# A change to a kernel

A Trainium2 kernel in raw Bass. Each change is traced through the code before it is run; then its result is given, and at the end why.

## The inputs

From the reference program:

~~~python
kernel_name = 'mk_seq_preln_d1_jaxref_r4_1a1d56'
~~~

The reference program's inputs, by name, type and shape:

~~~text
L0_attn_x: float32 [2, 1024, 512]
L0_attn_w_norm: float32 [512]
L0_attn_W_in: float32 [512, 2048]
L0_attn_conv_w: float32 [4, 1024]
L0_attn_conv_b: float32 [1024]
L0_attn_W_xp: float32 [1024, 160]
L0_attn_W_dt: float32 [128, 1024]
L0_attn_b_dt: float32 [1024]
L0_attn_A_log: float32 [1024, 16]
L0_attn_D: float32 [1024]
L0_attn_W_out: float32 [1024, 512]
L0_ffn_norm_w: float32 [512]
L0_ffn_router_w: float32 [32, 512]
L0_ffn_w1: float32 [32, 512, 512]
L0_ffn_w2: float32 [32, 256, 512]
L0_ffn_sg: float32 [512, 512]
L0_ffn_su: float32 [512, 512]
L0_ffn_sd: float32 [512, 512]
~~~

## The kernel

This version passes the check below. Parts that the changes do not touch are left out, as marked.

~~~python
from contextlib import ExitStack
import numpy as np
import concourse.bass as bass
from concourse import mybir
ALU = mybir.AluOpType
ACT = mybir.ActivationFunctionType
AX = mybir.AxisListType
F32 = mybir.dt.float32
F16 = mybir.dt.float16
I32 = mybir.dt.int32
U32 = mybir.dt.uint32
P = 128
NB, LEN, DM = 2, 1024, 512
T = NB * LEN
TT = T // P
DI, NS, DR, KW = 1024, 16, 128, 4
KC = DM // P
DC = DI // P
SEG = 512
# ... lines 20 to 24 left out
E, FI, TOPK = 32, 256, 4
ROW = DM + E
FC = FI // P
SH = 512
NT = T * TOPK // P + E
RING = 4
FREE_FROM = 18048
PASS = 4
EPS_LN, EPS_RMS_A, EPS_RMS_F = 1e-5, 1e-5, 1e-6
EXP_TABLES = "natural_log_exp_and_others"
class Chain:
    def __init__(self, eng, sem, base=0):
        self.eng, self.sem, self.base, self.n = eng, sem, base, 0
    def add(self, ins):
        ins.then_inc(self.sem, 1)
        self.n += 1
    def settle(self):
        self.eng.wait_ge(self.sem, self.base + self.n)
class Memory:
    def __init__(self, nc, offset):
        self.nc, self.free, self.home = nc, offset, {}
    def size(self, shape, dt):
        n = 2 if dt == F16 else 4
        for extent in shape[1:]:
            n *= extent
        return (n + 31) // 32 * 32
    def new(self, name, shape, dt=F32):
        self.home[name] = self.free
        self.free += self.size(shape, dt)
        return self.nc.alloc_sbuf_tensor_at(name, shape, dt, offset=self.home[name])
    def over(self, name, first, shape, dt=F32, skip=0):
        self.home[name] = self.home[first] + skip
        return self.nc.alloc_sbuf_tensor_at(name, shape, dt, offset=self.home[name])
def constants(nc, c, ctx, dram):
    sb = lambda name, shape, dt=F32: ctx.enter_context(nc.sbuf_tensor(name, shape, dt))
    c.ident, c.ones, c.tri = sb("ident", [P, P]), sb("ones", [P, P]), sb("tri", [P, P])
    made = ctx.enter_context(nc.semaphore("const_made"))
    with nc.Block() as block:
        @block.gpsimd
        def _(eng):
            eng.memset(c.ident[:], 0.0).then_inc(made, 1)
            eng.memset(c.ones[:], 1.0).then_inc(made, 1)
            eng.wait_ge(made, 2)
            eng.affine_select(out=c.ident[:], in_=c.ident[:], compare_op=ALU.not_equal, fill=1.0, base=0,
                              pattern=[[-1, P]], channel_multiplier=1).then_inc(made, 1)
            eng.affine_select(out=c.tri[:], in_=c.ones[:], compare_op=ALU.is_gt, fill=0.0, base=0,
                              pattern=[[1, P]], channel_multiplier=-1).then_inc(made, 1)
            eng.wait_ge(made, 4)
def front(nc, c, dram):
    ctx = ExitStack()
    with ctx:
        def sem(name):
            return ctx.enter_context(nc.semaphore(name))
        bank = [ctx.enter_context(nc.psum_tensor(f"bank{i}", [P, SEG], F32)) for i in range(8)]
        da, du_ps, y_ps, work = bank[0:4], bank[4], bank[5], bank[6:8]
        mem = Memory(nc, FREE_FROM)
        new, over = mem.new, mem.over
        h = new("h", [P, NQ, Q, SEG])
        b_rep, c_rep = new("b_rep", [P, NS, SEG]), new("c_rep", [P, NS, SEG])
# ... lines 84 to 102 left out
        c.base = over("base", "h", [P, TT, DM])
        c.norm_f = new("norm_w_f", [P, KC])
        w_r = new("w_router", [P, KC, E])
        w_g, w_u = over("w_sg", "xnT", [P, KC, SH]), over("w_su", "xnT", [P, KC, SH], skip=KC * SH * 4)
        w_d = over("w_sd", "w_in", [P, SH // P, DM])
        flT = over("flat_T", "b_rep", [P, TT, KC, P])
        flat = over("flat_rows", "xa", [P, 2 * ST, DM])
        gs, act = over("gate_silu", "delta", [P, 2, SH]), over("act_shared", "zs", [P, 2, SH])
        actT = over("act_shared_T", "spl", [P, 2, SH // P, P])
        blank = over("blank_row", "w_out", [P, ROW])
        eps_f = new("eps_f", [P, 1])
        f_st6, f_mv = new("f_st6", [P, NSEG, ST, 6]), new("f_mv", [P, NSEG, ST, 2])
        f_lnv, f_rvar, f_ms = new("f_lnv", [P, ST]), new("f_rvar", [P, ST]), new("f_ms", [P, ST])
        f_rstd, f_rrms, f_nmean = new("f_rstd", [P, NSEG, ST]), new("f_rrms", [P, ST]), new("f_nmean", [P, ST])
        f_scale, f_bias = new("f_scale", [P, NSEG, ST]), new("f_bias", [P, NSEG, ST])
# ... lines 118 to 125 stand in the diff
            placed_at[0] += mem.size(shape, dt)
            assert placed_at[0] <= mem.size([P, 2, DC, SEG], F32)
            return tensor
        c.slot_token = inside("slot_token", [P, NT + RING])
        c.tile_ring, c.tile_need = inside("tile_ring", [1, NT], I32), inside("tile_need", [1, NT], I32)
        c.expert_end = inside("expert_end", [1, E], I32)
        c.rows_sent = inside("rows_sent", [1, 1], I32)
        c.tile_wait = inside("tile_wait", [1, NT], I32)
        c.pass_live = inside("pass_live", [1, NT // PASS + 2], I32)
        mx, sm = inside("mx", [P, TT]), inside("sm", [P, TT])
        prob = inside("prob", [P, TT, E])
        top = inside("top", [P, TT, 8])
        top_i = inside("top_i", [P, TT, 8], U32)
        idx = inside("idx", [P, TT, TOPK])
        dest = inside("dest", [P, TT, TOPK])
        wfull = inside("wfull", [P, TT, E])
        trash, miss = inside("trash", [P, 1]), inside("miss", [P, NT])
        oh = inside("oh", [P, TOPK, TT, E])
        mask, cum = inside("mask", [P, TT, E]), inside("cum", [P, TT + 1, E])
        cnt, nt, end, zero = inside("cnt", [P, E]), inside("nt", [P, E]), inside("end", [P, E]), inside("zero", [P, E])
        off = inside("off", [P, E])
        NM = T // P
        posn, hit = inside("posn", [P, TT, E]), inside("hit", [P, TT, E])
        cmp = over("cmp", "hit", [P, E, NM])
        lo_i, hi_i = inside("lo_i", [P, TT * TOPK], I32), inside("hi_i", [P, TT * TOPK], I32)
        dest_i = inside("dest_i", [P, TT * TOPK], I32)
        lo, hi = inside("lo", [P, TT * TOPK]), inside("hi", [P, TT * TOPK])
        iota_i, iota = inside("iota_i", [P, P], I32), inside("iota", [P, P])
        tok_i, tok, tok1 = inside("tok_i", [P, TT], I32), inside("tok", [P, TT]), inside("tok1", [P, TT])
        thr_i, thr = inside("thr_i", [P, NM], I32), inside("thr", [P, NM])
        assert T <= 2048
        iota_h = inside("iota_h", [P, P], F16)
        ecmp, etile = inside("ecmp", [P, E]), inside("etile", [P, 1])
        eprev, same = inside("eprev", [P, 1]), inside("same", [P, 1])
        pair_i, pair_f = inside("pair_i", [1, NT], I32), inside("pair_f", [1, NT])
        wait_f = inside("wait_f", [1, NT])
# ... lines 162 to 167 left out
        gu_ps = [(bank[0], bank[1]), (bank[2], bank[3])]
        LISTED = E + 2 * NT
        names = ("const_ready small_loaded aneg_ready diag_ready xp_loaded out_loaded stat_done mv_chain mv_ready ln_chain "
                 "rvar_ready ms_ready rrms_ready scales_ready pool_chain xn_ready tap_done "
                 "conv_chain xs_ready bcd_written sp_chain sp_ready delta_ready "
                 "du_made du_ready bq_made b3_made da_ready scan_done state_saved weighed cmul_done y_summed gate_done "
                 "xr_ready").split()
        S = {n: sem("m_" + n) for n in names}
# ... lines 176 to 181 left out
        xb_loaded = [sem(f"m_xb_loaded{u}") for u in range(2)]
        x1_stored = [sem(f"m_x1_stored{u}") for u in range(2)]
        work_full = [sem(f"m_work_full{u}") for u in range(2)]
# ... lines 185 to 193 stand in the diff
        small = [(norm_w[:], dram.w_norm), (a_neg[:], dram.a_log), (conv_w[:], dram.conv_w),
                 (conv_b[:], dram.conv_b), (b_dt[:], dram.b_dt), (d_skip[:], dram.d_skip),
                 (c.norm_f[:], dram.norm_w), (w_r[:], dram.router_w)]
        shared = [(w_g[:], dram.sg), (w_u[:], dram.su), (w_d[:], dram.sd)]
# ... lines 198 to 245 left out
            gaps[3].insert(0, ("dt", (g + 2) // DC, g + 2, 0))
            return [[it for it in gap if 0 <= it[1] < NSEG] for gap in gaps]
        opening = [("turn", 0, i, 0) for i in range(ST)] + [("in", 0, j, 0) for j in range(DC)]
# ... lines 249 to 267 stand in the diff
        for it in opening + [it for g in range(LAST + 1) for gap in gap_items(g) for it in gap] + closing:
            key = it[:3]
            if it[0] in UNBANKED:
# ... lines 271 to 279 left out
        def filled(eng, kind, s, i):
            u, n = where[kind, s, i]
# ... lines 282 to 286 left out
        def gap_of(g, gap, kind, half=0):
# ... lines 288 to 292 left out
        with nc.Block() as block:
            @block.sync
            def _(eng):
                def load_in(n):
# ... lines 297 to 300 left out
                    eng.dma_start(w_in[:, n % 2], dram.w_in_x[n % DC]).then_inc(in_loaded[n % 2], 16)
                def load_res(g):
# ... lines 303 to 306 left out
                    eng.dma_start(w_res[:, g % 2], dram.w_in_res[g % DC]).then_inc(res_loaded[g % 2], 16)
                def load_dt(g):
# ... lines 309 to 312 left out
                    eng.dma_start(w_dt[:, g % 2], dram.w_dt[g % DC]).then_inc(dt_loaded[g % 2], 16)
                def load_xa(kind, s, i):
# ... lines 315 to 323 left out
                    eng.dma_start(xa[:, n % 2], dram.x[s * ST + i]).then_inc(xa_loaded[n % 2], 16)
                def load_xb(s, i):
                    n = s * ST + i
                    after(eng, x1_stored[n % 2], 16 * (n // 2))
                    eng.dma_start(xb[:, n % 2], dram.x[n]).then_inc(xb_loaded[n % 2], 16)
                def store_x1(s, i):
                    n = s * ST + i
                    read(eng, "out", s, i)
                    eng.dma_start(dram.x1[n], xb[:, n % 2]).then_inc(x1_stored[n % 2], 16)
# ... lines 333 to 359 left out
                for i in range(ST):
                    eng.dma_start(h[:, 0, i, :], dram.x[i]).then_inc(x_loaded[0], 16)
# ... lines 362 to 365 left out
                for i in range(ST):
                    eng.dma_start(h[:, 1, i, :], dram.x[ST + i]).then_inc(x_loaded[1], 16)
                load_xa("turn", 1, 0)
                load_xa("turn", 1, 1)
                eng.dma_start(w_xp[:], dram.w_xp).then_inc(S["xp_loaded"], 16)
# ... lines 371 to 374 left out
                    load_res(g)
                write_bc(0)
                for q in range(NQ):
                    load_b(0, q)
                    load_c(0, q)
                eng.wait_ge(F["blank_made"], 1)
                eng.dma_start(dram.flat[T:T + P, :], blank[:]).then_inc(F["blank_stored"], 16)
                eng.dma_start(dram.out[TT], blank[:, 0:DM]).then_inc(F["blank_stored"], 16)
                eng.wait_ge(F["blank_stored"], 32)
                eng.dma_start(w_out[:], dram.w_out).then_inc(S["out_loaded"], 16)
                load_in(DC)
                load_in(DC + 1)
                load_dt(2)
                for g in range(LAST + 1):
                    s, d = divmod(g, DC)
# ... lines 390 to 425 left out
                def load_x1(q):
# ... lines 427 to 429 left out
                    eng.dma_start(c.base[:, q * ST:(q + 1) * ST, :], dram.x1_seg[q]).then_inc(f_loaded[q], 16)
                def reload_xb(i):
                    filled(eng, "out", NSEG - 1, i - 2)
                    n = (NSEG - 1) * ST + i
                    eng.dma_start(xb[:, n % 2], dram.x[n]).then_inc(xb_loaded[n % 2], 16)
                def store_flat(g):
                    eng.wait_ge(F["flat_ready"], (g + 1) * ST)
                    a = g % 2 * ST
                    eng.dma_start(dram.flat_seg[g], flat[:, a:a + ST, :]).then_inc(flat_stored[g % 2], 16)
                def load_w1(e):
                    eng.wait_ge(S["cmul_done"], LAST * NQ + e + 1)
                    eng.dma_start(c.w1r[:, e], dram.w1[e]).then_inc(c.w_landed[e], 16)
                def store_base(i):
                    read(eng, "dn", 0, i)
                    eng.dma_start(dram.out[i], c.base[:, i, :]).then_inc(c.base_stored, 16)
# ... lines 445 to 459 left out
                for e in range(RING):
                    eng.dma_start(c.w2r[:, e], dram.w2[e]).then_inc(c.w_landed[e], 16)
                store_flat(3)
                for i in range(3):
                    store_base(i)
                eng.wait_ge(F["weights_ready"], 1)
                eng.dma_start(dram.flat_w, wfull[:]).then_inc(c.weights_stored, 16)
                for i in range(3, TT):
                    store_base(i)
            @block.scalar
            def _(eng):
                eng.preload_act_table_set(EXP_TABLES)
# ... lines 472 to 479 left out
                def root_mean(s):
                    eng.wait_ge(S["ms_ready"], s + 1)
                    after(eng, S["scales_ready"], s)
# ... lines 483 to 485 left out
                def normed(s, i):
                    if s >= NSEG:
                        return
                    eng.wait_ge(S["scales_ready"], s + 1)
# ... lines 490 to 629 left out
                def last_out(i):
                    ps, taken = filled(eng, "out", NSEG - 1, i)
                    eng.activation(c.base[:, (NSEG - 1) * ST + i, :], ps[:], ACT.Copy).then_inc(taken, 1)
# ... lines 633 to 639 left out
                def flat_root(g):
                    eng.wait_ge(F["ms_ready"], g + 1)
                    after(eng, F["scales_ready"], g)
# ... lines 643 to 645 left out
                def flat_row(t):
                    g, i = divmod(t, ST)
                    eng.wait_ge(F["scales_ready"], g + 1)
                    if g >= 2:
                        eng.wait_ge(flat_stored[g % 2], 16 * (g // 2))
                        filled(eng, "ft", 0, t - 2 * ST)
                    eng.activation(flat[:, t % (2 * ST), :], c.base[:, t, :], ACT.Identity, scale=f_scale[:, g, i:i + 1],
                                   bias=f_bias[:, g, i:i + 1]).then_inc(F["flat_ready"], 1)
                def base_row(t):
                    g, i = divmod(t, ST)
                    eng.wait_ge(F["flat_ready"], t + 1)
# ... lines 657 to 663 stand in the diff
                    ps, taken = filled(eng, "at", 0, i)
                    if i >= 2:
                        filled(eng, "dn", 0, i - 2)
# ... lines 667 to 696 left out
                eng.activation(prob[:], prob[:], ACT.Exp).then_inc(F["exp_done"], 1)
# ... lines 698 to 705 left out
            def _(eng):
# ... lines 707 to 751 left out
                def spread(g, q):
# ... lines 753 to 761 left out
                    eng.tensor_tensor(h[:, q, a:b], du_ps[:].unsqueeze(1).to_broadcast([P, b - a, SEG]),
                                      b_rep[:, Q * q + a:Q * q + b, :], ALU.mult).then_inc(S["bq_made"], 1)
# ... lines 764 to 772 left out
                def gate(g):
                    if g < 0:
                        return
                    s, d = divmod(g, DC)
                    x = xs[:, s % 2, d, :]
                    eng.wait_ge(S["y_summed"], g * NQ + NQ)
                    read(eng, "z", s, g)
                    eng.tensor_tensor(x, y_ps[:], zs[:, g % 2], ALU.mult).then_inc(S["gate_done"], 1)
# ... lines 781 to 808 left out
                def flat_stat(t):
# ... lines 810 to 814 left out
                    eng.bn_stats(f_st6[:, g, i, :], c.base[:, t, :]).then_inc(F["stat"], 1)
# ... lines 816 to 820 left out
                def flat_turned(t):
                    ps, taken = filled(eng, "ft", 0, t)
                    eng.tensor_tensor(flT[:, t], ps[:].rearrange("p (k t) -> p k t", k=KC),
# ... lines 824 to 829 stand in the diff
                def add(i):
                    ps, taken = filled(eng, "dn", 0, i)
                    eng.wait_ge(F["base_made"], i + 1)
                    eng.tensor_tensor(c.base[:, i, :], c.base[:, i, :], ps[:], ALU.add).then_inc(taken, 1)
                ch = Chain(eng, F["chain"])
                row = lambda ap, n: ap.unsqueeze(2).to_broadcast([P, ap.shape[1], n])
                def route_scores():
                    eng.wait_ge(F["logits_done"], 1)
                    logits = logit_ps[:].rearrange("p (t e) -> p t e", t=TT)
                    ch.add(eng.tensor_reduce(mx[:], logits, AX.X, ALU.max))
                    ch.settle()
                    eng.tensor_tensor(prob[:], logits, row(mx[:], E), ALU.subtract).then_inc(F["max_ready"], 1)
                    eng.wait_ge(F["iota_made"], 3)
                    for a, b in ((iota, iota_i), (iota_h, iota_i), (tok, tok_i), (thr, thr_i)):
                        ch.add(eng.tensor_copy(a[:], b[:]))
                    ch.add(eng.memset(zero[:], 0.0))
                    ch.add(eng.memset(cum[:, 0, :], 0.0))
                    ch.add(eng.memset(c.slot_token[:, NT:], 0.0))
                    eng.wait_ge(F["exp_done"], 1)
                    ch.add(eng.tensor_reduce(sm[:], prob[:], AX.X, ALU.add))
# ... lines 850 to 852 left out
                    ch.add(eng.tensor_tensor(prob[:], prob[:], row(sm[:], E), ALU.mult))
                    ch.settle()
                    for t in range(TT):
                        ch.add(eng.max(top[:, t, :], prob[:, t, :]))
                    ch.settle()
                def route_ids():
                    for t in range(TT):
                        ch.add(eng.max_index(top_i[:, t, :], top[:, t, :], prob[:, t, :]))
# ... lines 861 to 865 left out
                def route_mask():
                    ex = iota[:, 0:E].unsqueeze(1).to_broadcast([P, TT, E])
                    for k in range(TOPK):
                        ch.add(eng.tensor_tensor(oh[:, k], ex, row(idx[:, :, k], E), ALU.is_equal))
                    ch.settle()
                    ch.add(eng.tensor_tensor(mask[:], oh[:, 0], oh[:, 1], ALU.add))
                    ch.add(eng.tensor_tensor(hit[:], oh[:, 2], oh[:, 3], ALU.add))
                    ch.settle()
                    ch.add(eng.tensor_tensor(mask[:], mask[:], hit[:], ALU.add))
                    for t in range(TT):
                        ch.settle()
                        ch.add(eng.tensor_tensor(cum[:, t + 1, :], cum[:, t, :], mask[:, t, :], ALU.add))
                    ch.settle()
                    eng.memset(hit[:], 0.0).then_inc(F["mask_ready"], 1)
                def route_counts():
                    ch.add(eng.tensor_tensor(prob[:], prob[:], row(sm[:], E), ALU.mult))
                    ch.settle()
                    eng.tensor_tensor(wfull[:], prob[:], mask[:], ALU.mult).then_inc(F["weights_ready"], 1)
                    ch.add(eng.tensor_scalar(trash[:], tok[:, 0:1], float(T + 1), None, ALU.add))
                    ch.add(eng.tensor_scalar(tok1[:], tok[:], 1.0, None, ALU.add))
                    eng.wait_ge(F["counted"], 1)
                    ch.add(eng.tensor_copy(cnt[:], count_ps[:, 0:E]))
                    ch.settle()
                    ch.add(eng.tensor_tensor(cmp[:], row(cnt[:], NM), thr[:].unsqueeze(1).to_broadcast([P, E, NM]), ALU.is_gt))
                    ch.settle()
# ... lines 891 to 896 left out
                    ch.add(eng.tensor_tensor(off[:], end[:], nt[:], ALU.subtract))
                    ch.add(eng.tensor_scalar(ecmp[:], end[:], tok[:, 0:1], None, ALU.is_le))
                    ch.settle()
# ... lines 900 to 912 stand in the diff
                    ch.add(eng.tensor_scalar(pair_i[:], pair_i[:], 254, None, ALU.bitwise_and))
                    ch.settle()
                    ch.add(eng.tensor_copy(pair_f[:], pair_i[:]))
                    ch.add(eng.tensor_scalar(off[:], off[:], float(P), None, ALU.mult))
                    ch.settle()
                def route_places():
                    ch.add(eng.tensor_tensor(posn[:], rank_ps[:].rearrange("p (t e) -> p t e", t=TT),
                                             off[:].unsqueeze(1).to_broadcast([P, TT, E]), ALU.add))
# ... lines 921 to 926 left out
                def route_tables():
# ... lines 928 to 941 left out
                    ch.add(eng.scalar_tensor_tensor(wait_f[:], count_ps[0:1, E + NT:E + 2 * NT], -16.0, pair_f[:],
# ... lines 943 to 954 left out
                    ch.add(eng.tensor_scalar(c.rows_sent[:], passes[:], float(16 * PASS // 2), None, ALU.mult))
                    ch.add(eng.tensor_scalar(c.tile_ring[:], c.tile_ring[:], RING - 1, None, ALU.bitwise_and))
                def route_hot(t):
                    if t >= HOT:
                        eng.wait_ge(F["placed"], t - HOT + 1)
                    for k in range(TOPK):
                        n = t * TOPK + k
                        eng.tensor_scalar(oh_lo[:, t % HOT, k], iota_h[:], lo[:, n:n + 1], None, ALU.is_equal)\
                            .then_inc(F["hot_ready"], 1)
                        eng.tensor_scalar(oh_hi[:, t % HOT, k], iota_h[:, 0:NT], hi[:, n:n + 1], tok1[:, t:t + 1],
                                          ALU.is_equal, ALU.mult).then_inc(F["hot_ready"], 1)
                def route_list():
                    eng.wait_ge(F["placed"], TT)
                    slots = count_ps[:, LISTED:LISTED + NT]
                    ch.add(eng.tensor_scalar(miss[:], slots, 0.0, trash[:], ALU.is_equal, ALU.mult))
                    ch.settle()
                    ch.add(eng.scalar_tensor_tensor(c.slot_token[:, 0:NT], slots, -1.0, miss[:], ALU.add, ALU.add))
                    ch.settle()
                    for u in range(PASS):
                        eng.tensor_copy(c.which[:, u:u + 1], c.slot_token[:, u:u + 1]).then_inc(F["which_ready"], 1)
                def route(i):
                    if i == 0:
                        route_mask()
                    elif i == 1:
                        route_counts()
                    elif i == 2:
                        route_places()
                    elif i == 3:
                        route_tables()
                    elif i < 8:
# ... lines 985 to 1006 left out
                mult(0)
                route_ids()
# ... lines 1009 to 1014 stand in the diff
            def _(eng):
                eng.memset(eps_ln[:], EPS_LN)
# ... lines 1017 to 1019 left out
                eng.memset(blank[:], 0.0).then_inc(F["blank_made"], 1)
# ... lines 1021 to 1026 left out
                def scales(s):
# ... lines 1028 to 1035 left out
                    eng.tensor_tensor(n_bias[:, s, :], nmean[:], n_scale[:, s, :], ALU.mult).then_inc(S["scales_ready"], 1)
# ... lines 1037 to 1044 left out
                def spread(g, q):
# ... lines 1046 to 1053 left out
                    eng.tensor_tensor(h[:, q, a:b], du[:].unsqueeze(1).to_broadcast([P, b - a, SEG]),
                                      b_rep[:, Q * q + a:Q * q + b, :], ALU.mult).then_inc(S["b3_made"], 1)
# ... lines 1056 to 1094 left out
                def flat_scales(g):
# ... lines 1096 to 1101 left out
                    eng.tensor_tensor(f_bias[:, g, :], f_nmean[:], f_scale[:, g, :], ALU.mult).then_inc(F["scales_ready"], 1)
                for g in range(NSEG):
                    flat_square(g)
                    flat_scales(g)
                filled(eng, "out", NSEG - 1, ST - 1)
                eng.iota(iota_i[:], pattern=[[1, P]], base=0, channel_multiplier=0).then_inc(F["iota_made"], 1)
                eng.iota(tok_i[:], pattern=[[P, TT]], base=0, channel_multiplier=1).then_inc(F["iota_made"], 1)
                eng.iota(thr_i[:], pattern=[[P, NM]], base=0, channel_multiplier=0).then_inc(F["iota_made"], 1)
                eng.sem_inc(c.held_done, 1)
                for u in range(2):
                    eng.wait_ge(flat_stored[u], 32)
                filled(eng, "ft", 0, TT - 1)
                eng.wait_ge(c.weights_stored, 16)
                for u in range(PASS):
                    eng.wait_ge(F["which_ready"], u + 1)
                    eng.wait_ge(c.held_done, u + 1)
                    eng.tensor_tensor(c.held[:], c.ones[:, 0:1], c.ones[:, 0:1], ALU.mult).then_inc(c.held_done, 1)
                    eng.indirect_dma_start(out=c.xg[:, u, :], out_offset=None, in_=dram.flat,
                                           in_offset=bass.IndirectOffsetOnAxis(ap=c.which[:, u:u + 1], axis=0))\
                        .then_inc(c.gathered[u], 16)
            @block.tensor
            def _(eng):
# ... lines 1124 to 1127 left out
                def run(it):
                    kind, s, i, half = it
# ... lines 1130 to 1164 left out
                    elif kind == "out":
                        eng.wait_ge(S["out_loaded"], 16)
                        eng.wait_ge(S["gate_done"], s * DC + (half + 1) * (DC // 2))
                        for d in range(half * DC // 2, (half + 1) * DC // 2):
                            eng.matmul(out[:], xs[:, s % 2, d, i * P:(i + 1) * P], w_out[:, d, :], start=(d == 0), stop=False)
                        if half:
                            n = s * ST + i
                            eng.wait_ge(S["xr_ready"], n + 1)
                            eng.matmul(out[:], c.ident[:], xb[:, n % 2], start=False, stop=True).then_inc(work_full[u], 1)
# ... lines 1174 to 1180 left out
                    elif kind == "dt":
# ... lines 1182 to 1184 left out
                    elif kind == "ft":
                        eng.wait_ge(F["flat_ready"], i + 1)
                        for k in range(KC):
                            ins = eng.transpose(out[:, k * P:(k + 1) * P], flat[:, i % (2 * ST), k * P:(k + 1) * P], c.ident[:])
                        ins.then_inc(work_full[u], 1)
                    elif kind == "lg":
                        eng.wait_ge(S["small_loaded"], NSM)
                        read(eng, "ft", 0, i)
                        for k in range(KC):
                            ins = eng.matmul(logit_ps[:, i * E:(i + 1) * E], flT[:, i, k, :], w_r[:, k, :],
# ... lines 1195 to 1208 stand in the diff
                            ins = eng.transpose(out[:, k * P:(k + 1) * P], act[:, i % 2, k * P:(k + 1) * P], c.ident[:])
                        ins.then_inc(work_full[u], 1)
                    elif kind == "dn":
                        read(eng, "at", 0, i)
# ... lines 1213 to 1215 left out
                    elif kind == "rt" and i == 1:
                        eng.wait_ge(F["mask_ready"], 1)
                        eng.matmul(rank_ps[:], c.tri[:], mask[:].rearrange("p t e -> p (t e)"), start=True, stop=False)
                        eng.matmul(rank_ps[:], c.ones[:], cum[:, 0:TT, :].rearrange("p t e -> p (t e)"), start=False, stop=True)
                        eng.matmul(count_ps[:, 0:E], c.ones[:], cum[:, TT, :], start=True, stop=True).then_inc(F["counted"], 1)
                    elif kind == "rt" and i == 2:
                        eng.wait_ge(F["tiles_ready"], 2)
# ... lines 1223 to 1225 left out
                    elif kind == "rt" and 5 <= i < 5 + TT // HOT:
                        for t in range((i - 5) * HOT, (i - 4) * HOT):
# ... lines 1228 to 1232 left out
                            ins.then_inc(F["placed"], 1)
# ... lines 1234 to 1254 left out
def experts(nc, c, dram):
    ctx = ExitStack()
    with ctx:
        U = PASS
# ... lines 1259 to 1262 left out
        which, held, gathered, xg = c.which, c.held, c.gathered, c.xg
        mem = Memory(nc, c.late)
        sb = mem.new
# ... lines 1266 to 1272 stand in the diff
        y = sb("y", [P, U, DM])
        names = ("which_ready xT_done xT_ready h_done silu_done act_ready aT_done aT_ready y_done y_ready "
                 "expert_ready share_ready sent").split()
        S = {n: ctx.enter_context(nc.semaphore("e_" + n)) for n in names}
# ... lines 1277 to 1279 left out
        def tiles(eng, body):
            with eng.Fori(0, NT // U) as r:
                with eng.If(live(eng, r + 1) > 0):
                    for p in range(0, U, 2):
                        body(r, p)
        with nc.Block() as block:
            @block.sync
            def _(eng):
                for e in range(RING - 1):
                    eng.wait_ge(c.w_landed[e], 32)
                    eng.sem_inc(S["expert_ready"], 1)
                with eng.Fori(0, E // RING - 1) as r:
                    for u in range(RING):
# ... lines 1293 to 1295 left out
                        eng.dma_start(c.w1r[:, u], dram.w1[ds].rearrange("a p k n -> (a p) k n")).then_inc(c.w_landed[u], 16)
                        eng.dma_start(c.w2r[:, u], dram.w2[ds].rearrange("a p k n -> (a p) k n")).then_inc(c.w_landed[u], 16)
                        prev = (u - 1) % RING
                        eng.wait_ge(c.w_landed[prev], r * 32 + (32 if u == 0 else 64))
                        eng.sem_inc(S["expert_ready"], 1)
                eng.wait_ge(c.w_landed[RING - 1], E // RING * 32)
                eng.sem_inc(S["expert_ready"], 1)
            @block.gpsimd
            def _(eng):
                eng.sem_inc(S["sent"], U)
                def gather(r, u):
                    eng.wait_ge(S["xT_done"], r * U + (u + 1))
                    eng.wait_ge(S["which_ready"], r * U + (u + 1))
                    eng.wait_ge(c.held_done, r * U + (u + 1))
                    eng.tensor_tensor(held[:], c.ones[:, 0:1], c.ones[:, 0:1], ALU.mult).then_inc(c.held_done, 1)
                    eng.indirect_dma_start(out=xg[:, u, :], out_offset=None, in_=dram.flat,
                                           in_offset=bass.IndirectOffsetOnAxis(ap=which[:, u:u + 1], axis=0))\
                        .then_inc(gathered[u], 16)
                def scatter(r, u):
                    j = r * U + u
                    eng.wait_ge(S["y_ready"], j + (1 + 2))
                    if not (isinstance(j, int) and j < 2):
                        eng.wait_ge(added[u % 2], r * (8 * U) + u // 2 * 16)
                    if not (isinstance(j, int) and j == 0):
                        eng.wait_ge(added[1 - u % 2],
                                    eng.value_load(c.tile_wait[0:1, bass.ds(j, 1)], min_val=16, max_val=8 * NT))
                    eng.wait_ge(S["sent"], j + U)
# ... lines 1323 to 1352 left out
            def _(eng):
                eng.sem_inc(S["aT_ready"], 2)
                def pair(r, p):
                    for i in (0, 1):
                        j = r * U + (p + i)
                        eng.wait_ge(S["h_done"], j + 1)
                        eng.wait_ge(S["act_ready"], j + 1)
                        eng.activation(gs[:, i], h_ps[i][:, 0:FI], ACT.Silu).then_inc(S["silu_done"], 1)
                    for i in (0, 1):
                        j = r * U + (p + i)
                        eng.wait_ge(S["aT_done"], j + (1 + 2))
                        eng.activation(aT[:, i], aT_ps[i][:, 0:FI].rearrange("p (k t) -> p k t", k=FC), ACT.Copy)\
                            .then_inc(S["aT_ready"], 1)
                tiles(eng, pair)
            @block.vector
# ... lines 1368 to 1374 stand in the diff
                    eng.tensor_tensor(xT[:, i], xT_ps[i][:].rearrange("p (k t) -> p k t", k=KC),
                                      c.norm_f[:].unsqueeze(2).to_broadcast([P, KC, P]), ALU.mult).then_inc(S["xT_ready"], 1)
                def pair(r, p):
                    for i in (0, 1):
                        j = r * U + (p + i)
                        eng.wait_ge(S["silu_done"], j + 1)
                        eng.wait_ge(S["aT_done"], j + 1)
                        eng.tensor_tensor(act[:, i], gs[:, i], h_ps[i][:, FI:2 * FI], ALU.mult).then_inc(S["act_ready"], 1)
                    for i in (0, 1):
                        rows_out(r * U + (p + i + 2), i)
                    for i in (0, 1):
                        j = r * U + (p + i)
                        need = eng.value_load(c.tile_need[0:1, bass.ds(j, 1)], min_val=1, max_val=E)
                        eng.wait_ge(gathered[p + i], r * 16 + 16)
                        eng.tensor_scalar(share[:, p + i:p + i + 1], xg[:, p + i, bass.ds(need + (DM - 1), 1)], 0.0, None,
                                          ALU.add).then_inc(S["share_ready"], 1)
                        eng.tensor_scalar(which[:, p + i:p + i + 1], c.slot_token[:, bass.ds(r * U + (p + i + U), 1)], 0.0, None,
                                          ALU.add).then_inc(S["which_ready"], 1)
                    for i in (0, 1):
                        j = r * U + (p + i)
                        eng.wait_ge(S["y_done"], j + 2)
                        eng.wait_ge(S["share_ready"], j + 1)
                        eng.wait_ge(S["sent"], j + 3)
# ... lines 1398 to 1409 stand in the diff
                    eng.wait_ge(gathered[p + i], pass_ * 16 + 16)
                    eng.wait_ge(S["xT_ready"], j + 1)
                    for k in range(KC):
                        ins = eng.transpose(xT_ps[i][:, k * P:(k + 1) * P], xg[:, p + i, k * P:(k + 1) * P], c.ident[:])
                    ins.then_inc(S["xT_done"], 1)
                def pair(r, p):
                    ring = []
                    for i in (0, 1):
                        j = r * U + (p + i)
                        ring.append(eng.value_load(c.tile_ring[0:1, bass.ds(j, 1)], min_val=0, max_val=RING - 1))
                        need = eng.value_load(c.tile_need[0:1, bass.ds(j, 1)], min_val=1, max_val=E)
                        eng.wait_ge(S["expert_ready"], need)
                        eng.wait_ge(S["xT_ready"], j + (1 + 2))
                        eng.wait_ge(S["act_ready"], j + 1)
# ... lines 1424 to 1427 left out
                    for i in (0, 1):
                        rows_in(r * U + (p + i + 2), (p + 2) % U, i, r + (p + 2) // U)
                    for i in (0, 1):
                        j = r * U + (p + i)
                        eng.wait_ge(S["act_ready"], j + (1 + 2))
                        eng.wait_ge(S["aT_ready"], j + 1)
                        for k in range(FC):
                            ins = eng.transpose(aT_ps[i][:, k * P:(k + 1) * P], act[:, i, k * P:(k + 1) * P], c.ident[:])
                        ins.then_inc(S["aT_done"], 1)
                    for i in (0, 1):
                        j = r * U + (p + i)
                        eng.wait_ge(S["aT_ready"], j + (1 + 2))
                        eng.wait_ge(S["y_ready"], j + 1)
                        for k in range(FC):
# ... lines 1442 to 1449 stand in the diff
        pass
    c = Shared()
    with ExitStack() as ctx:
        constants(nc, c, ctx, dram)
        c.w_landed = [ctx.enter_context(nc.semaphore(f"w_landed{u}")) for u in range(RING)]
        c.gathered = [ctx.enter_context(nc.semaphore(f"e_gathered{u}")) for u in range(PASS)]
        c.held_done = ctx.enter_context(nc.semaphore("e_held"))
        c.base_stored = ctx.enter_context(nc.semaphore("base_stored"))
        c.weights_stored = ctx.enter_context(nc.semaphore("weights_stored"))
        front(nc, c, dram)
        experts(nc, c, dram)
class Dram:
    pass
def tensors(nc, arrays):
    def given(name):
        a = arrays[name]
        return nc.dram_tensor("in_" + name, a.shape, mybir.dt.from_np(a.dtype), kind="ExternalInput").ap()
# ... lines 1467 to 1470 left out
    d.b_dt, d.d_skip, d.a_log = given("b_dt"), given("d_skip"), given("a_log")
    d.w_xp, d.w_dt, d.w_out = given("w_xp"), given("w_dt"), given("w_out")
    d.norm_w, d.router_w = given("norm_w"), given("router_w")
    d.sg, d.su, d.sd = given("sg"), given("su"), given("sd")
    d.w1, d.w2 = given("w1"), given("w2")
    d.bcd = nc.dram_tensor("bcd", (NB * HALVES, 2 * NS, SEG), F32, kind="Internal").ap()
    d.out = nc.dram_tensor("out", (TT + 1, P, DM), F32, kind="ExternalOutput").ap()
    d.out_rows = d.out.rearrange("t p n -> (t p) n")
    d.x1 = nc.dram_tensor("x1", (TT, P, DM), F32, kind="Internal").ap()
    d.flat = nc.dram_tensor("flat", (T + P, ROW), F32, kind="Internal").ap()
    d.flat_seg = d.flat[0:T, 0:DM].rearrange("(s t p) n -> s p t n", t=ST, p=P)
    d.flat_w = d.flat[0:T, DM:ROW].rearrange("(t p) e -> p t e", p=P)
    d.x_seg = d.x.rearrange("(s t) p n -> s p t n", t=ST)
    d.x1_seg = d.x1.rearrange("(s t) p n -> s p t n", t=ST)
    return d
def kernel(**inputs):
    import concourse.bacc as bacc
    from concourse.bass_utils import run_bass_kernel_spmd as run
    g = {k: np.asarray(v) for k, v in inputs.items()}
# ... lines 1490 to 1492 left out
    w_in = a("W_in").reshape(KC, P, 2, DC, P)
    arrays = {
        "x": cont(a("x").reshape(TT, P, DM)),
# ... lines 1496 to 1511 left out
    dram = tensors(nc, arrays)
# ... lines 1513 to 1515 left out
~~~

## The check

Each version is built for the chip and then run in the instruction-level simulator with its race detector on. The run must end, and the outputs must be finite and agree with the reference within bounds. A version can fail by a data race, a semaphore race, a deadlock, NaN or inf, wrong values, a read of memory that it has not written, or a refusal by the build. The simulator fills memory that was never written with NaN and refuses most reads of bytes that still belong to an earlier tile. The race detector takes semaphore waits and drains, with what follows from them, as order. Queue order serves between TensorE's matmuls and transposes, except in the row-tile case below; on another engine it does not order a compute instruction's write after an earlier compute instruction's read, whatever the distance. It also counts as data races, when nothing orders them, two engines on one PSUM bank and 32-partition quadrant, reads included; two matmuls from different row tiles of one tiling mode into one bank and quadrant; and two Pool instructions in which different Q7 cores both read or both write the same 16 partitions, the cores being counted from each operand's start partition. A wait on an engine's compute instruction covers its earlier compute instructions. Most reads of SBUF or PSUM bytes last written under another tensor's name are refused, padding included.

## Change 1, to the kernel above

~~~diff
--- before.py
+++ after.py
@@ -118,8 +118,9 @@
         fr_scale, fr_bias = new("fr_scale", [P, NSEG, ST]), new("fr_bias", [P, NSEG, ST])
         c.w1r, c.w2r = over("w1_ring", "c_rep", [P, RING, KC, 2 * FI]), over("w2_ring", "w_out", [P, RING, FC, DM])
         c.xg = over("xg", "xa", [P, PASS, ROW])
+        c.xT = over("xT", "b_rep", [P, 2, KC, P])
         c.which, c.held = new("which", [P, PASS], I32), new("held", [P, 1])
-        c.late = mem.home["b_rep"]
+        c.late = mem.home["b_rep"] + mem.size([P, 2, KC, P], F32)
         placed_at = [0]
         def inside(name, shape, dt=F32):
             tensor = mem.over(name, "xs", shape, dt, skip=placed_at[0])
@@ -185,9 +186,9 @@
         work_free = [sem(f"m_work_free{u}") for u in range(2)]
         x_loaded = [sem(f"m_x_loaded{u}") for u in range(2)]
         f_names = ("blank_made blank_stored shared_loaded stat mv_ready ln_chain rvar_ready ms_ready rrms_ready pool_chain "
-                   "scales_ready flat_ready base_made logits_done gu_done silu_done act_ready "
+                   "scales_ready flat_ready base_made logits_done gate_done up_done silu_done act_ready "
                    "iota_made chain max_ready exp_done mask_ready weights_ready counted tiles_ready tiles_turned hot_ready "
-                   "placed which_ready").split()
+                   "placed which_ready xt_done").split()
         F = {n: sem("f_" + n) for n in f_names}
         f_loaded = [sem(f"f_loaded{q}") for q in range(NSEG - 1)]
         flat_stored = [sem(f"f_flat_stored{u}") for u in range(2)]
@@ -249,19 +250,21 @@
         opening += [("bc", 0, 0, 0), ("bc", 0, 0, 1), ("dtr", 0, 0, 0), ("dtr", 0, 0, 1), ("turn", 1, 0, 0)]
         opening += [("dt", 0, 0, 0), ("z", 0, 0, 0), ("dt", 0, 1, 0)]
         HALVED = ("out", "dtr", "bc")
-        UNBANKED = ("lg", "gu", "rt")
+        UNBANKED = ("lg", "gate", "up", "xt", "rt")
         def closing_items():
             last = lambda i, half: ("out", NSEG - 1, i, half)
-            ft, lg, gu = (lambda t: ("ft", 0, t, 0)), (lambda t: ("lg", 0, t, 0)), (lambda i: ("gu", 0, i, 0))
+            ft, lg, xt = (lambda t: ("ft", 0, t, 0)), (lambda t: ("lg", 0, t, 0)), (lambda u: ("xt", 0, u, 0))
+            gate, up = (lambda i: ("gate", 0, i, 0)), (lambda i: ("up", 0, i, 0))
             at, dn, rt = (lambda i: ("at", 0, i, 0)), (lambda i: ("dn", 0, i, 0)), (lambda i: ("rt", 0, i, 0))
             items = [last(0, 0), last(0, 1), last(1, 0), ft(0), last(1, 1), ft(1), last(2, 0), ft(2), lg(0), last(2, 1),
                      ft(3), lg(1), last(3, 0), ft(4), lg(2), ft(5), last(3, 1), ft(6), lg(3), ft(7)]
             for t in range(4, 8):
                 items += [lg(t), ft(t + 4)]
             items += [lg(t) for t in range(8, 12)]
-            items += [gu(0), ft(12), ft(13), lg(12), ft(14), lg(13), ft(15), lg(14), lg(15)]
+            items += [gate(0), up(0), ft(12), ft(13), lg(12), ft(14), lg(13), ft(15), lg(14), lg(15)]
             for i in range(TT):
-                items += ([gu(i + 1)] if i + 1 < TT else []) + [at(i), dn(i), rt(i)]
+                items += [gate(i + 1), at(i), up(i + 1)] if i + 1 < TT else [at(i), xt(0), xt(1)]
+                items += [dn(i), rt(i)]
             return items
         closing = closing_items()
         where, uses, held, turn = {}, [0, 0], None, 0
@@ -657,7 +660,7 @@
                     x = c.base[:, t, :]
                     eng.activation(x, x, ACT.Identity, scale=fr_scale[:, g, i:i + 1], bias=fr_bias[:, g, i:i + 1])                        .then_inc(F["base_made"], 1)
                 def silu_gate(i):
-                    eng.wait_ge(F["gu_done"], i + 1)
+                    eng.wait_ge(F["gate_done"], i + 1)
                     after(eng, F["act_ready"], i - 1)
                     eng.activation(gs[:, i % 2], gu_ps[i % 2][0][:], ACT.Silu).then_inc(F["silu_done"], 1)
                 def act_turned(i):
@@ -824,6 +827,7 @@
                                       c.norm_f[:].unsqueeze(2).to_broadcast([P, KC, P]), ALU.mult).then_inc(taken, 1)
                 def mult(i):
                     eng.wait_ge(F["silu_done"], i + 1)
+                    eng.wait_ge(F["up_done"], i + 1)
                     if i >= 2:
                         filled(eng, "at", 0, i - 2)
                     eng.tensor_tensor(act[:, i % 2], gs[:, i % 2], gu_ps[i % 2][1][:], ALU.mult).then_inc(F["act_ready"], 1)
@@ -900,13 +904,13 @@
                     ch.add(eng.tensor_reduce(etile[:], ecmp[:], AX.X, ALU.add))
                     ch.settle()
                     ch.add(eng.tensor_scalar(ecmp[:], end[:], tok[:, 0:1], None, ALU.is_lt))
-                    ch.add(eng.tensor_scalar(same[:], etile[:], float(E), None, ALU.is_lt))
+                    ch.add(eng.tensor_scalar(same[:], etile[:], float(E), None, ALU.is_ge))
                     ch.settle()
                     ch.add(eng.tensor_reduce(eprev[:], ecmp[:], AX.X, ALU.add))
                     ch.settle()
                     ch.add(eng.tensor_tensor(eprev[:], eprev[:], etile[:], ALU.is_equal))
                     ch.settle()
-                    eng.tensor_tensor(same[:], same[:], eprev[:], ALU.mult).then_inc(F["tiles_ready"], 1)
+                    eng.tensor_tensor(same[:], same[:], eprev[:], ALU.max).then_inc(F["tiles_ready"], 1)
                     eng.tensor_scalar(etile[:], etile[:], float(E - 1), None, ALU.min).then_inc(F["tiles_ready"], 1)
                     ch.add(eng.tensor_scalar(pair_i[:], iota_i[0:1, 0:NT], 1, None, ALU.add))
                     ch.settle()
@@ -1009,6 +1013,11 @@
                 for i in range(TT):
                     if i + 1 < TT:
                         mult(i + 1)
+                    if i == TT - 1:
+                        for u in (0, 1):
+                            eng.wait_ge(F["xt_done"], u + 1)
+                            eng.tensor_tensor(c.xT[:, u], gu_ps[0][u][:].rearrange("p (k t) -> p k t", k=KC),
+                                              c.norm_f[:].unsqueeze(2).to_broadcast([P, KC, P]), ALU.mult)
                     add(i)
                     route(i)
             @block.gpsimd
@@ -1195,14 +1204,20 @@
                                              start=(k == 0), stop=(k == KC - 1))
                         if i == TT - 1:
                             ins.then_inc(F["logits_done"], 1)
-                    elif kind == "gu":
+                    elif kind in ("gate", "up"):
                         eng.wait_ge(F["shared_loaded"], 16 * len(shared))
                         read(eng, "ft", 0, i)
                         after(eng, F["act_ready"], i - 1)
-                        for w, to in ((w_g, gu_ps[i % 2][0]), (w_u, gu_ps[i % 2][1])):
-                            for k in range(KC):
-                                ins = eng.matmul(to[:], flT[:, i, k, :], w[:, k, :], start=(k == 0), stop=(k == KC - 1))
-                        ins.then_inc(F["gu_done"], 1)
+                        w, to, made = {"gate": (w_g, gu_ps[i % 2][0], "gate_done"), "up": (w_u, gu_ps[i % 2][1], "up_done")}[kind]
+                        for k in range(KC):
+                            ins = eng.matmul(to[:], flT[:, i, k, :], w[:, k, :], start=(k == 0), stop=(k == KC - 1))
+                        ins.then_inc(F[made], 1)
+                    elif kind == "xt":
+                        eng.wait_ge(c.gathered[i], 16)
+                        eng.wait_ge(F["act_ready"], TT - 1)
+                        for k in range(KC):
+                            ins = eng.transpose(gu_ps[0][i][:, k * P:(k + 1) * P], c.xg[:, i, k * P:(k + 1) * P], c.ident[:])
+                        ins.then_inc(F["xt_done"], 1)
                     elif kind == "at":
                         eng.wait_ge(F["act_ready"], i + 1)
                         for k in range(SH // P):
@@ -1266,7 +1281,7 @@
         into = sb("into", [P, U], I32)
         share = sb("share", [P, U])
         sent = sb("sent", [P, 1])
-        xT = sb("xT", [P, 2, KC, P])
+        xT = c.xT
         gs = sb("gs", [P, 2, FI])
         act = sb("act", [P, 2, FI])
         aT = sb("aT", [P, 2, FC, P])
@@ -1368,7 +1383,7 @@
             def _(eng):
                 eng.sem_inc(S["act_ready"], 2)
                 eng.sem_inc(S["y_ready"], 2)
-                eng.sem_inc(S["xT_ready"], 2)
+                eng.sem_inc(S["xT_ready"], 2 + 2)
                 eng.sem_inc(S["which_ready"], U)
                 def rows_out(j, i):
                     eng.wait_ge(S["xT_done"], j + (1 + U))
@@ -1398,12 +1413,10 @@
                         eng.tensor_scalar(into[:, p + i:p + i + 1], c.slot_token[:, bass.ds(j, 1)], 0.0, None, ALU.add)
                         eng.tensor_scalar(y[:, p + i, :], y_ps[i][:], share[:, p + i:p + i + 1], None, ALU.mult)\
                             .then_inc(S["y_ready"], 1)
-                for i in (0, 1):
-                    rows_out(i, i)
                 tiles(eng, pair)
             @block.tensor
             def _(eng):
-                eng.sem_inc(S["xT_done"], U)
+                eng.sem_inc(S["xT_done"], U + 2)
                 eng.sem_inc(S["aT_done"], 2)
                 eng.sem_inc(S["y_done"], 1)
                 def rows_in(j, p, i, pass_):
@@ -1442,8 +1455,6 @@
                             ins = eng.matmul(y_ps[i][:], aT[:, i, k, :], c.w2r[:, bass.ds(ring[i], 1), k, :].rearrange("p a n -> p (a n)"),
                                              start=(k == 0), stop=(k == FC - 1))
                         ins.then_inc(S["y_done"], 1)
-                for i in (0, 1):
-                    rows_in(i, 0, i, 0)
                 tiles(eng, pair)
 def build(nc, dram):
     class Shared:
~~~

### Trace

1. The diff, hunk by hunk.
 - H1: `c.xT` [P,2,KC,P] placed over `b_rep`; `c.late` moves up by its size.
 - H2: `gu_done` becomes `gate_done` and `up_done`; `xt_done` is new.
 - H3: items `gu` become `gate` and `up`; `up(i+1)` goes after `at(i)`; `xt(0)`, `xt(1)` come before `dn(15)`.
 - H4, H5: `silu_gate` waits on `gate_done`; `mult` also waits on `up_done`.
 - H6: `same` becomes `is_ge E`, combined by `max` instead of `is_lt E` combined by `mult`.
 - H7: Vector writes `c.xT` from `gu_ps[0][u]` at i = 15.
 - H8: TensorE code for gate, up and xt.
 - H9: experts use `c.xT`.
 - H10, H11, H12: `xT_ready` starts at 4, `xT_done` at 6, and the prologue `rows_out` and `rows_in` calls go.

2. H1 bytes. xT is 2*4*128*4 = 4096 bytes. `flat_T` on the same base is 16*4*128*4 = 32768, so xT covers `flT[:, 0:2]`. Experts then need 4096 + 96 (into, share, sent) + 3*2048 (gs, act, aT) + 8192 (y) = 18528 for the printed tensors. That stays under the 32768 of `b_rep`, so `w1_ring` over `c_rep` is untouched. The old layout had the same sum.

3. Does the xT write race with reads of `flT[:, 0:2]`? Those readers are lg(0), lg(1), gate/up(0) and gate/up(1) on TensorE, all issued before xt(0). Vector waits `F["xt_done"], u + 1`, and a wait on an engine's compute instruction covers its earlier compute instructions. gate/up(15) read `flT[:, 15]`, outside the 4096 bytes. Vector's own older write of flT is ordered through `read(eng, "ft", 0, i)` and then `xt_done`. Closed.

4. The gate/up split. gate(i) and up(i) wait act_ready i-1, which is mult(i-2), the previous user of `gu_ps[i % 2]`; its silu preceded that mult. For i = 2: act_ready 1, mult(0) finished. silu_gate(i) reads the gate bank after gate_done i+1 while `up` writes the other bank, so there is no bank pair. mult(i) waits both silu_done and up_done i+1. Trip 15: banks 2 and 3, act_ready 14. Good.

5. Does the moved `up` close a cycle? TensorE at i = 0: gate(1), at(0), up(1), dn(0), rt(0). at(0) needs mult(0), which needs up(0), issued earlier. Vector then runs mult(1), add(0), route(0); mult(1) needs up(1), which stands behind at(0) only. dn(0) needs ScalarE to have turned at(0), which needs no later Vector work. At i = 1, rt(1) waits mask_ready from route(0), and route(1) waits `counted` from rt(1) after add(1). The order of banked items is still at, dn, so the bank alternation stands. No cycle.

6. xt(0) and xt(1). They write banks 0 and 1, last read by silu(14) and mult(14). The wait `act_ready >= TT - 1` = 15 is mult(14). Each source slot is covered by `gathered[i] >= 16`. The gathers need `which_ready`, `weights_stored`, `flat_stored` and `ft(15)`. weights_stored follows store_base(0..2), hence add(0..2), all before i = 15. route_list's call stands in omitted lines; it waits placed TT, whose matmuls are at rt(5) onward, `5 + TT // HOT` with HOT not shown. Nothing printed in the gather chain needs dn(15) or add(15). Four 128-column transposes fill each bank of 512, and 512 columns of xg are data. The Vector op has one PSUM input and one SBUF input, legal.

7. The xT writes carry no increment. Who orders them before the experts read? They precede add(15), whose `taken` increment the sync engine waits in store_base(15) through `read(eng, "dn", 0, 15)`. That covers the two writes before the block ends, and the handover between blocks carries the rest of the routing state as well. The same chain covers Vector's reads of banks 0 and 1. All 4096 bytes are written under the name xT before the first read.

8. Expert counters. Previously, after the prologue: xT_done 4+2 = 6, xT_ready 2+2 = 4. Now they start at these values. Tile 0: TensorE needs xT_ready 3, met. rows_in(2) needs 3, met; it raises xT_done to 7, and rows_out(2) waits 2+1+4 = 7. A refill of xg slot 0 for tile 4 waits xT_done 5, met by 6; the slot's transpose ended in the front block. Second pass: rows_in(4) waits gathered[0] 32. The removed waits on gathered 16 are now in xt. Counts agree.

9. H6. etile(t) counts experts with end <= t, eprev(t) those with end < t, i.e. the expert of tile t-1. `wait_f` takes `same` times -16, so same = 1 lowers `tile_wait` by one DMA. scatter(j) then no longer waits for scatter j-1, only for j-2 through `added[u % 2]`. Between tiles of one expert this is sound: their tokens differ and only an expert's last tile has missing slots.

10. What changes for tiles past the last expert, etile = E? Before: (E < E) = 0, product 0, full wait. Now: (E >= E) = 1, max 1, reduced wait. Do such tiles scatter? `tiles` runs all four tiles of a live pass, and `rows_sent` counts 16*PASS/2 per pass and parity. With N live tiles and N mod 4 not 0, tiles N up to the end of the pass are empty and run.

11. Where do they write? `miss` gives `trash` = tok + T + 1, less 1, so partition p goes to row T + p of `out_rows`. An empty tile hits all of T..T+127. Tile N-1 is normally a partly filled last tile and hits T + p for its missing slots. Example N = 82: tile 82 (u = 2) waits added[0] for tile 80; for added[1] the full value covering tile 81 is 8*82 = 656 (pair 82) and now 640. So tile 81 may be in flight. Tile 83 likewise does not wait for 82, and both name the same 128 rows.

12. Does another wait cover it? `y_ready` concerns the data, and `sent >= j + U` counts j earlier sends; its increment and the scatter call stand in the omitted lines 1323 to 1352. The printed waits on `added` are the completion waits, and a separate relaxed one would be pointless if `sent` meant completion. The Trainium skill's DMA page says an accumulating DMA beside another access of the same bytes must wait for the earlier one's semaphore, and that one queue does not order them. The added values are zeros in rows outside the result, so the values stay right; the order is what is missing.

13. Weighing. The xT move, the bank reuse and the counters close; their riskiest access, xT over flT, closes by `xt_done`. The remaining fault is H6: two scatters into the same rows of `out` in DRAM, unordered whenever the last live pass has an empty tile. It depends on N mod 4 and on the detector seeing rows of an indirect write. The old `is_lt E` term served precisely to keep those tiles waiting. The forecast is a data race on the trash rows.

Verdict before the run: it fails with a data race (chance of passing: 40 in 100).

### Result

The version failed with a data race.

~~~text
RaceCondition: Single-core race (core 0)
READ(out) without proper synchronization with prior op WRITE(out) that updates e_added0 to 640, but this READ only waited on e_added0 >= 624. Both are SDMA packets (numbered per (queue, engine) ring, over the whole run, in the order their producers registered them): prior is packet #160 on SWDGE queue 0 (qPoolDynamic) engine 0; current is packet #161 on SWDGE queue 0 (qPoolDynamic) engine 0: same ring (engine 0), but no packet from #160 up to (not including) #161 carries DMB, and a bit on the later packet itself orders nothing before it. Remedy: DMB on the earlier packet (or one between them)  [cut]
Prior Instruction I-9188 :  PL DMACopy out=[dt.float32@out_set:[[512, 2176], [1, 512]]] in=[dt.float32@y_8764_set+1024:[[2048, 128], [1, 512]], dt.int32@into_8758_set+2:[[4, 128], [1, 1]], R[Pool_last_index_9186]] queue=qPoolDynamic mode=Copy oob_is_err=True cce_op=AluOpType.add single_packet=False ant_dge_precooked=False  update:S[e_added0]+=16
Current Instruction I-9213 :  PL DMACopy out=[dt.float32@out_set:[[512, 2176], [1, 512]]] in=[dt.float32@y_8764_set+1536:[[2048, 128], [1, 512]], dt.int32@into_8758_set+3:[[4, 128], [1, 1]], R[Pool_last_index_9211]] queue=qPoolDynamic mode=Copy oob_is_err=True cce_op=AluOpType.add single_packet=False ant_dge_precooked=False  update:S[e_added1]+=16
~~~

## Trying a fix

Steps 9 to 12 found it. Prior column 2, `e_added0` to 640, is tile 78; current column 3 is tile 79. Its full wait 8 * 80 = 640 fell by 16 to 624, likely because `is_ge` and `max` set `same` for an empty tile.

~~~diff
--- before.py
+++ after.py
@@ -905,5 +905,5 @@
                     ch.settle()
                     ch.add(eng.tensor_scalar(ecmp[:], end[:], tok[:, 0:1], None, ALU.is_lt))
-                    ch.add(eng.tensor_scalar(same[:], etile[:], float(E), None, ALU.is_ge))
+                    ch.add(eng.tensor_scalar(same[:], etile[:], float(E), None, ALU.is_lt))
                     ch.settle()
                     ch.add(eng.tensor_reduce(eprev[:], ecmp[:], AX.X, ALU.add))
@@ -911,5 +911,5 @@
                     ch.add(eng.tensor_tensor(eprev[:], eprev[:], etile[:], ALU.is_equal))
                     ch.settle()
-                    eng.tensor_tensor(same[:], same[:], eprev[:], ALU.max).then_inc(F["tiles_ready"], 1)
+                    eng.tensor_tensor(same[:], same[:], eprev[:], ALU.mult).then_inc(F["tiles_ready"], 1)
                     eng.tensor_scalar(etile[:], etile[:], float(E - 1), None, ALU.min).then_inc(F["tiles_ready"], 1)
                     ch.add(eng.tensor_scalar(pair_i[:], iota_i[0:1, 0:NT], 1, None, ALU.add))
~~~

An empty tile has `etile` = E, so `is_lt` gives 0 and `mult` keeps it 0; tile 79 then waits for 640. Live tiles of one expert keep the reduced wait. No count of increments and no space changes. The xT move and the counters stay as they were. The remaining risk is a second fault there that this race hid, but steps 3 to 8 recount those paths as ordered. Chance of passing: 92 in 100.

The patched version passed the check.

The passing run confirms that restoring `is_lt` and `mult` closes the race and that the xT move and counters pass with them; the patched version was not run on a chip. It cures the fault by making each empty tile wait for its neighbour's scatter again. It gives up the shorter wait of empty tiles, even of one after a full last tile. By the code both lines are needed, though neither was tested alone.

## Why change 1 failed

The Trainium skill's DMA page gives the rule: an accumulating DMA must wait for the earlier one's semaphore on the same bytes, since one ring does not order them. Before the change, `is_lt` with `mult` kept the full wait for every empty tile. With `is_ge` and `max`, `same` is 1 for every empty tile, which gives tile 79 the printed wait of 624. On a chip the unordered accesses are real, but `blank` makes each trash addend zero, so by the code the values survive (not run).

The trace in hindsight. The forecast was right, by the real cause. Steps 10 and 11 decided it.

Step 13 is false in "whenever the last live pass has an empty tile": one empty tile after a completely full last tile meets no trash row of its neighbour; two empty tiles, or a last tile with missing slots, are needed.

Step 12 left `sent` open behind left-out lines; the result settles that it did not order the pair. Step 11's N = 82 was only an example. Step 6 on `route_list`, step 5 on ScalarE's order and step 8 on the gather for tile 4 rested on left-out call sites.

To carry over. When a change relaxes the wait between accumulating scatters, check the padding tiles and missing slots too: their dummy rows must be distinct between any two scatters that may now be in flight together.
